# Trimming the expert tile pipeline from the padded tile count to the exact one, with one shared loop helper for all engines

A Trainium2 kernel in raw Bass, reviewed for correctness before it was run.

## The reference

~~~python
import numpy as np
import jax
import jax.numpy as jnp
def _softmax(x, axis=-1):
    return jax.nn.softmax(x, axis=axis)
def _gelu(x):
    return jax.nn.gelu(x, approximate=True)
def _silu(x):
    return jax.nn.silu(x)
def _sigmoid(x):
    return jax.nn.sigmoid(x)
def _layernorm(x, axis=-1, eps=1e-05):
    m = jnp.mean(x, axis=axis, keepdims=True)
    v = jnp.var(x, axis=axis, keepdims=True)
    return (x - m) / jnp.sqrt(v + eps)
def _scatter_add(tgt, idx, src, axis=0):
    return tgt.at[idx].add(src)
def _segment_sum(src, seg, n):
    return jax.ops.segment_sum(src, seg, n)
kernel_name = 'mk_adj_ffn_d1_adj_r2_a7df5e'
def setup_inputs(seed: int=0):
    np.random.seed(seed)
    _w = jnp.asarray
    def _rec_inputs():
        import jax
        import jax.numpy as jnp
        _gk = jax.random.key(seed)
        x = -0.000929 + 1 * jax.random.normal(jax.random.fold_in(_gk, 1), (2048, 128), jnp.float32)
        _w = (1.0 + jnp.arange(2048, dtype=jnp.float32)) ** (-0.5)
        _w = _w / _w.mean()
        _pij = jnp.clip(0.00195312 * _w[:, None] * _w[None, :], 0.0, 1.0)
        _a = jax.random.uniform(jax.random.fold_in(_gk, 2), (2048, 2048)) < _pij
        _a = jnp.logical_or(_a, jnp.eye(2048, dtype=bool))
        _af = _a.astype(jnp.float32)
        adj = _af
        return (x, adj)
    x, adj = _rec_inputs()
    def _L0_gnn_setup():
        import jax, jax.numpy as jnp
        import numpy as np
        ALPHA = 0.2
        NEG_INF = -9000000000000000.0
        LN_EPS = 1e-05
        N = 2048
        IN_F = 128
        OUT_F = 128
        HEADS = 4
        HEAD_DIM = OUT_F // HEADS
        EDGE_PROB = 0.02
        key = jax.random.key(seed)
        kx, ka, kw, kav = jax.random.split(key, 4)
        x = jax.random.normal(kx, (N, IN_F), dtype=jnp.float32)
        adj = jax.random.bernoulli(ka, EDGE_PROB, (N, N)).astype(jnp.float32)
        adj = jnp.maximum(adj, jnp.eye(N, dtype=jnp.float32))
        def xavier(k, shape, gain=1.414):
            fan_in, fan_out = (shape[0], shape[1])
            bound = gain * np.sqrt(6.0 / (fan_in + fan_out))
            return jax.random.uniform(k, shape, jnp.float32, -bound, bound)
        W = xavier(kw, (IN_F, OUT_F))
        a = xavier(kav, (2 * HEAD_DIM, 1))
        gamma = jnp.ones((OUT_F,), dtype=jnp.float32)
        beta = jnp.zeros((OUT_F,), dtype=jnp.float32)
        return {'x': x, 'adj': adj, 'W': W, 'a': a, 'gamma': gamma, 'beta': beta}
    _L0_gnn_all = _L0_gnn_setup()
    _L0_gnn_in = {k: v for k, v in _L0_gnn_all.items() if k in ('W', 'a', 'gamma', 'beta')}
    del _L0_gnn_all
    def _L0_ffn_setup():
        import jax, jax.numpy as jnp
        import numpy as np
        D_MODEL = 128
        N_EXPERTS = 16
        HIDDEN = 256
        SCALE = 0.02
        key = jax.random.key(seed)
        ks = jax.random.split(key, 5)
        x = jax.random.normal(ks[0], (4, 4096, D_MODEL), dtype=jnp.float32)
        gate_w = jax.random.normal(ks[1], (D_MODEL, N_EXPERTS), dtype=jnp.float32) * SCALE
        gate_b = jnp.zeros((N_EXPERTS,), dtype=jnp.float32)
        w1 = jax.random.normal(ks[2], (N_EXPERTS, D_MODEL, HIDDEN), dtype=jnp.float32) * SCALE
        w2 = jax.random.normal(ks[3], (N_EXPERTS, D_MODEL, HIDDEN), dtype=jnp.float32) * SCALE
        w3 = jax.random.normal(ks[4], (N_EXPERTS, HIDDEN, D_MODEL), dtype=jnp.float32) * SCALE
        return {'x': x, 'gate_w': gate_w, 'gate_b': gate_b, 'w1': w1, 'w2': w2, 'w3': w3}
    _L0_ffn_all = _L0_ffn_setup()
    _L0_ffn_in = {k: v for k, v in _L0_ffn_all.items() if k in ('gate_w', 'gate_b', 'w1', 'w2', 'w3')}
    del _L0_ffn_all
    return {'x': x, 'adj': adj, 'L0_gnn_W': _L0_gnn_in['W'], 'L0_gnn_a': _L0_gnn_in['a'], 'L0_gnn_gamma': _L0_gnn_in['gamma'], 'L0_gnn_beta': _L0_gnn_in['beta'], 'L0_ffn_gate_w': _L0_ffn_in['gate_w'], 'L0_ffn_gate_b': _L0_ffn_in['gate_b'], 'L0_ffn_w1': _L0_ffn_in['w1'], 'L0_ffn_w2': _L0_ffn_in['w2'], 'L0_ffn_w3': _L0_ffn_in['w3']}
def reference(x, adj, L0_gnn_W, L0_gnn_a, L0_gnn_gamma, L0_gnn_beta, L0_ffn_gate_w, L0_ffn_gate_b, L0_ffn_w1, L0_ffn_w2, L0_ffn_w3):
    import jax
    import jax.numpy as jnp
    def _L0_gnn_ref(x, adj, W, a, gamma, beta):
        import jax, jax.numpy as jnp
        import numpy as np
        ALPHA = 0.2
        NEG_INF = -9000000000000000.0
        LN_EPS = 1e-05
        N = 2048
        IN_F = 128
        OUT_F = 128
        HEADS = 4
        HEAD_DIM = OUT_F // HEADS
        EDGE_PROB = 0.02
        n = x.shape[0]
        head_dim = a.shape[0] // 2
        heads = W.shape[1] // head_dim
        h = (x @ W).reshape(n, heads, head_dim)
        src = jnp.einsum('nhd,d->nh', h, a[:head_dim, 0])
        dst = jnp.einsum('nhd,d->nh', h, a[head_dim:, 0])
        e = src[:, :, None] + dst.T[None, :, :]
        e = jnp.where(e > 0, e, ALPHA * e)
        mask = adj[:, None, :] > 0
        e = jnp.where(mask, e, NEG_INF)
        attn = jax.nn.softmax(e, axis=-1)
        out = jnp.einsum('nhm,mhd->nhd', attn, h)
        out = out.reshape(n, heads * head_dim)
        mu = jnp.mean(out, axis=-1, keepdims=True)
        var = jnp.var(out, axis=-1, keepdims=True)
        out = (out - mu) / jnp.sqrt(var + LN_EPS) * gamma + beta
        return out
    def _L0_ffn_ref(x, gate_w, gate_b, w1, w2, w3):
        import jax, jax.numpy as jnp
        import numpy as np
        D_MODEL = 128
        N_EXPERTS = 16
        HIDDEN = 256
        SCALE = 0.02
        n_experts = w1.shape[0]
        logits = jnp.einsum('bsd,de->bse', x, gate_w) + gate_b
        probs = jax.nn.softmax(logits, axis=-1)
        top_probs, top_idx = jax.lax.top_k(probs, 2)
        top_probs = top_probs / jnp.sum(top_probs, axis=-1, keepdims=True)
        dispatch = jnp.sum(jax.nn.one_hot(top_idx, n_experts, dtype=x.dtype) * top_probs[..., None], axis=-2)
        h1 = jnp.einsum('bsd,edh->bseh', x, w1)
        h2 = jnp.einsum('bsd,edh->bseh', x, w2)
        hidden = jax.nn.silu(h1) * h2
        expert_out = jnp.einsum('bseh,eho->bseo', hidden, w3)
        return jnp.einsum('bseo,bse->bso', expert_out, dispatch)
    x = x + _L0_gnn_ref(_layernorm(x, axis=-1), adj, L0_gnn_W, L0_gnn_a, L0_gnn_gamma, L0_gnn_beta)
    x = x + _L0_ffn_ref(_layernorm(x, axis=-1)[None], L0_ffn_gate_w, L0_ffn_gate_b, L0_ffn_w1, L0_ffn_w2, L0_ffn_w3)[0]
    return x
_drawn_inputs = setup_inputs
def setup_inputs(seed=0):
    import zlib
    import numpy as np
    out = dict(_drawn_inputs(seed))
    spreads = {'L0_gnn_gamma': (1.0, 0.2), 'L0_gnn_beta': (0.0, 0.1), 'L0_ffn_gate_b': (0.0, 0.8)}
    factors = {'L0_ffn_gate_w': 8.0, 'L0_ffn_w1': 8.0, 'L0_ffn_w2': 8.0, 'L0_ffn_w3': 8.0}
    for name, (base, spread) in spreads.items():
        noise = np.random.default_rng([zlib.crc32(name.encode()), seed]).standard_normal(out[name].shape)
        drawn = base * np.exp(spread * noise) if base else spread * noise
        out[name] = jnp.asarray(drawn.astype(out[name].dtype))
    for name, factor in factors.items():
        out[name] = (out[name] * factor).astype(out[name].dtype)
    return out
~~~

## The kernel before

This version passed the check below.

Parts that the change does not touch are left out, as marked.

~~~python
from contextlib import ExitStack
import concourse.bass as bass
from concourse import mybir
F32 = mybir.dt.float32
BF16 = mybir.dt.bfloat16
I32 = mybir.dt.int32
ALU = mybir.AluOpType
ACT = mybir.ActivationFunctionType
AX = mybir.AxisListType
P = 128
EPS = 1e-5
SHIFT = 60.0
STEEP = 1e20
BIG = 3.0e38
class Chain:
    def __init__(self, engine, sem):
        self.engine, self.sem, self.n = engine, sem, 0
    def post(self, instruction):
        self.n += 1
        instruction.then_inc(self.sem, 1)
    def wait(self):
        self.engine.wait_ge(self.sem, self.n)
# ... lines 23 to 25 left out
RING = 8
class Tile:
    def __init__(self, k, c):
        self.k, self.c = k, c
    def __add__(self, n):
        return Tile(self.k, self.c + n)
    def count(self, n=0):
        return self.k * RING + (self.c + n)
    def round(self, size, n=0):
        return self.k * (RING // size) + (self.c // size + n)
    def known(self):
        return isinstance(self.k, int)
    def within(self, total):
        return not self.known() or 0 <= self.count() < total
def wait_from_first(engine, sem, value):
    if not isinstance(value, int) or value > 0:
        engine.wait_ge(sem, value)
def build(nc, x, adj, w, a, gamma, beta, gate_w, gate_b, w1, w2, w3, out):
    N, D = x.shape
    T = N // P
    HD = a.shape[0] // 2
    H = w.shape[1] // HD
    E, _, F = w1.shape
    C1 = HD + 1
    C2 = 2 * C1
    BLK = 2
    BT = T // BLK
    BW = BT * P
    Q = -(-(2 * T + E - 1) // RING) * RING
    REGION = N + P
    ROW = D + 2
    ADJ = 5
    ADJ_PLACE = [0, 2, 1, 3, 4, 0, 2, 1]
    RS, RZ = 6, 8
    ON_DVE = [3, 7, 11, 15]
    ON_DVE_2 = [[], [], [2, 7], []]
    ON_ACT = [n for n in range(T) if n not in ON_DVE]
    STEPS = [h * T + n for h in range(H) for n in ON_ACT]
    STEPS += [(H + h) * T + n for h in range(H) for n in range(T) if n not in ON_DVE_2[h]]
    FC = F // P
    G = 8
    S0_BEFORE = {0: 6, 16: 9, 32: 12, 48: 15}
    S0_FROM = {0: 7, 8: 8, 16: 10, 24: 11, 32: 13, 40: 14}
    S0_AT = [4, 12, 18, 20, 28, 34, 35, 44, 50, 52]
    DIV_AT, STATS_AT = 20, 36
    CHOOSE_AT, SLOTS_AT = 44, 55
    TR_AT, LOGITS_AT, RANKS_AT = 36, 38, 53
    X1T_AT, ROWS2_AT, WEIGHTS_AT = [40, 41], 46, 50
    DIV2_AT = 63
    xg = nc.dram_tensor("slots", (E * REGION, ROW), F32, kind="Internal").ap()
    yg = nc.dram_tensor("expert_rows", (2 * N, D), F32, kind="Internal").ap()
    yg_v = yg.rearrange("(t p k) d -> p t (k d)", k=2, p=P)
    x_v = x.rearrange("(t p) d -> p t d", p=P)
    out_v = out.rearrange("(t p) d -> p t d", p=P)
    ctx = ExitStack()
    with ctx:
        def sb(name, shape, dt=F32):
            return ctx.enter_context(nc.sbuf_tensor(name, shape, dt))
        def sem(name):
            return ctx.enter_context(nc.semaphore(name))
# ... lines 86 to 91 left out
        HW = D + 2 * H
# ... lines 93 to 95 left out
        def tile_before(tile):
            return max((t for t in range(tile) if adj_slot(t) == adj_slot(tile)), default=None)
        adj_t = [R1[:, 0:N], R1[:, N:2 * N], R1[:, 6144:6144 + N]]
        adj_t += [srcb[:, h, :, :].rearrange("p b n -> p (b n)") for h in range(H - 2, H)]
# ... lines 100 to 168 left out
        banks = ctx.enter_context(nc.psum_tensor("banks", [P, 8, 512], F32))
# ... lines 170 to 259 left out
        slot_f = sb("slot_f", [P, 2, BT])
        slot_i = sb("slot_i", [P, BLK, 2, BT], I32)
        eid_f = sb("eid_f", [1, Q])
        eid = sb("eid", [1, 4 + Q + 4], I32)
        at_f = sb("at_f", [1, Q])
        live = sb("live", [1, Q])
        place = sb("place", [1, Q], I32)
        off_e = sb("off_e", [1, E])
        pad_f = sb("pad_f", [1, E])
        pad_at = sb("pad_at", [1, E], I32)
        block = ctx.enter_context(nc.Block())
        def parts_of(h):
            return [feat[:, h, :, k, :] for k in range(3)], f_pair[h // 2][:, h % 2, :, :, :]
        def times_columns(engine, h):
            _, f = parts_of(h)
            return engine.tensor_tensor(f[:, :, :, 0:HD],
                                        hh[:, :, HD * h:HD * (h + 1)].unsqueeze(2).to_broadcast([P, T, 2, HD]),
                                        f[:, :, :, HD:C1].to_broadcast([P, T, 2, HD]), ALU.mult)
        def write_src(engine, copy, n):
            h, c = divmod(n, 4)
            engine.wait_ge(s_src, n + 1)
            copy(srcb[:, h, c // 2, 512 * (c % 2):512 * (c % 2) + 512], P8[n % 6][:, :]
                 ).then_inc(s_srcs2 if n % 2 else s_srcs, 1)
        def joined(f):
            return f.rearrange("p t b c -> p t (b c)")
        def sums_at(t):
            return S0[:, t, :, :] if isinstance(t, int) else S0[:, bass.ds(t, 1), :, :].rearrange("p a h c -> p (a h) c")
        def numerators(engine, chain, blk, heads):
            of = slice(BT * blk, BT * (blk + 1))
            sums = S0[:, of, heads, :]
            wide = [P, BT, heads.stop - heads.start, C1]
            s1B = s1[blk][:, heads, :, 0:C1].rearrange("p h t c -> p t h c")
            s1D = s1[blk][:, heads, :, C1:C2].rearrange("p h t c -> p t h c")
            chain.post(engine.tensor_tensor(sums, sums, s1D, ALU.subtract))
            chain.post(engine.tensor_tensor(s1B, s1B, eA[:, of, heads].unsqueeze(3).to_broadcast(wide), ALU.mult))
            chain.wait()
            chain.run(engine.tensor_tensor(sums, sums, eC[:, of, heads].unsqueeze(3).to_broadcast(wide), ALU.mult))
            engine.tensor_tensor(sums, sums, s1B, ALU.add).then_inc(s_num, 1)
        def load_a(engine, side):
            engine.wait_ge(s_ablk, 1)
            for h in range(H):
                engine.dma_start(a_blk[HD * h:HD * (h + 1), side * H + h:side * H + h + 1],
                                 a[HD * side:HD * (side + 1), :]).then_inc(s_ald, 16)
        def pad_experts(engine, half):
            engine.wait_ge(s_pads, 1)
            with engine.Fori(half * E // 2, (half + 1) * E // 2) as e:
                at = engine.value_load(pad_at[0:1, bass.ds(e, 1)], min_val=0, max_val=E * REGION - P)
                engine.dma_start(xg[bass.ds(at, P), :], pad_rows[:]).then_inc(s_pad, 16)
        def over_tiles(engine, step):
            for c in range(RING):
                step(Tile(0, c))
            with engine.Fori(1, Q // RING) as k:
                for c in range(RING):
                    step(Tile(k, c))
            for c in range(3):
                step(Tile(Q // RING, c))
        @block.sync
        def _(sp):
            for half_of_x in range(2):
                of = slice(BT * half_of_x, BT * (half_of_x + 1))
                sp.dma_start(x_sb[:, of, :], x_v[:, of, :]).then_inc(s_xld[half_of_x], 16)
            sp.dma_start(w_ext[:, 0:D], w).then_inc(s_wld, 16)
            load_a(sp, 1)
            for tile in range(BT + 2):
                if tile_before(tile) is not None:
                    sp.wait_ge(s_mask, tile_before(tile) + 1)
                sp.dma_start(adj_t[adj_slot(tile)], adj[P * tile:P * (tile + 1), :]).then_inc(s_adj[adj_slot(tile)], 16)
            with sp.Fori(1, BT // 2) as k:
                for r in range(2):
                    sp.wait_ge(s_mask, k * 2 + (BT + r - 1))
                    sp.dma_start(adj_t[adj_slot(BT + r)], adj[bass.ds(k * (2 * P) + P * (BT + r), P), :]
                                 ).then_inc(s_adj[adj_slot(BT + r)], 16)
            sp.wait_ge(s_z, T + H * T)
            sp.wait_ge(s_s0, BT)
            sp.dma_start(x_again, x_v).then_inc(s_xag, 16)
            sp.wait_ge(s_z, T + BLK * H * T)
            sp.wait_ge(s_s0, T)
            sp.wait_ge(s_mtr, 2 * T)
            sp.wait_ge(s_zu, RZ + BLK * H * T)
            sp.dma_start(w12[:, :, 0:F], w1.rearrange("e d f -> d e f")).then_inc(s_w12, 16)
            sp.dma_start(w12[:, :, F:2 * F], w2.rearrange("e d f -> d e f")).then_inc(s_w12, 16)
            sp.dma_start(w3_sb, w3.rearrange("e (c p) o -> p e c o", p=P)).then_inc(s_w3, 16)
            pad_experts(sp, 0)
            sp.wait_ge(s_eid, 1)
            sp.wait_ge(s_pad, 16 * E)
            sp.wait_ge(s_sc, 16 * 2 * T)
            def load_tile(tile):
                at = place[0:1, tile.c:tile.c + 1] if tile.known() else place[0:1, bass.ds(tile.count(), 1)]
                at = sp.value_load(at, min_val=0, max_val=E * REGION - P)
                if not tile.known():
                    sp.wait_ge(s_yst[tile.c % 4], tile.round(4, 1 - RING // 4) * 16)
                sp.dma_start(xg_t[tile.c % RING], xg[bass.ds(at, P), :]).then_inc(s_xg[tile.c % RING], 16)
            for c in range(RING):
                load_tile(Tile(0, c))
            with sp.Fori(1, Q // RING) as k:
                for c in range(RING):
                    load_tile(Tile(k, c))
            for r in range(4):
                sp.wait_ge(s_yst[r], 16 * (Q // 4))
            for g in range(G):
                n = T // G
                sp.dma_start(y_pair[:, n * g:n * (g + 1), :], yg_v[:, n * g:n * (g + 1), :]).then_inc(s_gath[g], 16)
            for g in range(G):
                n = T // G
                sp.wait_ge(s_fin, g + 1)
                sp.dma_start(out_v[:, n * g:n * (g + 1), :], tmp[:, n * g:n * (g + 1), :]).then_inc(s_out, 16)
            sp.wait_ge(s_out, 16 * G)
        @block.gpsimd
        def _(pool):
            g = nc.gpsimd
            chain = Chain(pool, s_pool)
            g.memset(a_blk[:, :], 0.0).then_inc(s_ablk, 1)
            for tile, value in ((ident, 0.0), (neg_half, -0.5), (ones_f, 1.0), (before, 1.0), (ones_b, 1.0),
                                (pad_rows, 0.0), (lt_e, 1.0)):
# ... lines 374 to 380 left out
            chain.post(g.affine_select(out=lt_e[:], in_=lt_e[:], compare_op=ALU.is_gt, fill=0.0, base=0,
                                       pattern=[[1, E], [-1, E]], channel_multiplier=0))
            for tile, step, count, first in ((first_e, -1, E, E), (k128, P, T, 0), (qtile, 1, Q, 0),
                                             (region, REGION, E, 0), (e_row, 1, E, 0)):
                chain.post(g.iota(tile[:], pattern=[[step, count]], base=first, channel_multiplier=0,
                                  allow_small_or_imprecise_dtypes=True))
            chain.post(g.iota(goes_to[:], pattern=[[1, 2], [2 * P, T]], base=0, channel_multiplier=2))
            chain.post(g.iota(pad_rows[:, D:D + 1].bitcast(I32), pattern=[[0, 1]], base=2 * N, channel_multiplier=0))
            chain.run(g.memset(eid[:], 0))
            def root(k, of):
                pool.wait_ge(s_var, k)
                g.tensor_tensor(rstd[:, of], vare[:, of], neg_half[:, of], ALU.pow).then_inc(s_rstd, 1)
            one_block = slice(0, BT)
            root(1, one_block)
            root(2, slice(BT, T))
            pool.wait_ge(s_dloc, 1)
            g.partition_all_reduce(dmax[:], dloc[:], P, bass.bass_isa.ReduceOp.max).then_inc(s_dmax, 1)
            pool.wait_ge(s_exp, 4)
            pool.wait_ge(s_hs, 6)
            for h in range(2, H):
                part, f = parts_of(h)
# ... lines 402 to 406 left out
            def scatter(blk, k, tiles=range(BT)):
                pool.wait_ge(s_slot, blk + 1)
                if k == 0:
                    pool.wait_ge(s_xn, T + BT * (blk + 1))
                    pool.wait_ge(s_rowA, blk + 1)
                    pool.wait_ge(s_wt, 2 * blk + 1)
                else:
                    pool.wait_ge(s_rowB, blk + 1)
                    pool.wait_ge(s_rowC, blk + 1)
                    pool.wait_ge(s_wt, 2 * blk + 2)
                for t in tiles:
                    g.indirect_dma_start(
                        out=xg, out_offset=bass.IndirectOffsetOnAxis(ap=slot_i[:, blk, k, t:t + 1], axis=0),
                        in_=row_k[blk][k][:, t, :], in_offset=None).then_inc(s_sc, 16)
            pool.wait_ge(s_acc, 4 * H)
            pool.wait_ge(s_s0f, 2 + BT)
            pool.wait_ge(s_exp, 6)
            numerators(g, chain, 0, slice(0, H))
            pool.wait_ge(s_xag, 16)
            pool.wait_ge(s_gld, 64)
            g.tensor_tensor(x_again, x_again, bet[:, :].unsqueeze(1).to_broadcast([P, T, D]), ALU.add).then_inc(s_xb, 1)
            g.partition_all_reduce(gcs[:], gw[:], P, bass.bass_isa.ReduceOp.add).then_inc(s_gcs, 1)
            root(3, one_block)
            first, wide = slice(0, BT), [P, BT, D]
            mean_b, rstd_b = (part[:, first].unsqueeze(2).to_broadcast(wide) for part in (mean, rstd))
            chain.run(g.tensor_tensor(normed, gat, mean_b, ALU.subtract))
            chain.run(g.tensor_tensor(normed, normed, gam[:, :].unsqueeze(1).to_broadcast(wide), ALU.mult))
            pool.wait_ge(s_rstd, 3)
            chain.run(g.tensor_tensor(normed, normed, rstd_b, ALU.mult))
            pool.wait_ge(s_xb, 1)
            g.tensor_tensor(x1[:, first, :], normed, x_again[:, first, :], ALU.add).then_inc(s_x1, BT)
            root(4, one_block)
            pool.wait_ge(s_x1, BT)
            row = row_k[0][0][:, :, 0:D]
            chain.run(g.tensor_tensor(row, x1[:, first, :], mean_b, ALU.subtract))
            pool.wait_ge(s_rstd, 4)
            g.tensor_tensor(row, row, rstd_b, ALU.mult).then_inc(s_xn, BT)
            pool.wait_ge(s_acc, 4 * (2 * H - 1))
            pool.wait_ge(s_s0f, 2 + T)
            numerators(g, chain, 1, slice(0, H - 1))
            scatter(0, 0)
            root(5, one_block)
            scatter(0, 1, range(BT // 2))
            root(6, one_block)
            scatter(0, 1, range(BT // 2, BT))
            scatter(1, 0)
            scatter(1, 1)
            with pool.Fori(0, Q // RING) as k:
                for c in range(RING):
                    tile = Tile(k, c)
                    pool.wait_ge(s_ys, tile.count(1))
                    pool.sem_inc(s_turn2, 1)
                    g.indirect_dma_start(
                        out=yg, out_offset=bass.IndirectOffsetOnAxis(ap=xg_t[c][:, D:D + 1].bitcast(I32), axis=0),
                        in_=y_t[c % 4], in_offset=None, bounds_check=2 * N - 1, oob_is_err=False,
                    ).then_inc(s_yst[c % 4], 16)
        @block.scalar
        def _(act):
            s = nc.scalar
            load_a(act, 0)
            for dst, src in ((gam, gamma), (bet, beta), (gb, gate_b)):
                act.dma_start(dst[:], src.partition_broadcast(P)).then_inc(s_gld, 16)
            act.dma_start(gw[:], gate_w).then_inc(s_gld, 16)
            def write_maskT(tile):
                k = tile if isinstance(tile, int) else tile[0]
                for b in range(2):
                    if isinstance(tile, int):
                        act.wait_ge(s_mtr, 2 * tile + b + 1)
                        to = maskT[:, tile // BT, 8 * b:8 * (b + 1), P * (tile % BT):P * (tile % BT + 1)]
                    else:
                        h, r = tile
                        act.wait_ge(s_mtr, h * 4 + (2 * (BT + r) + b + 1))
                        to = maskT[:, 1, 8 * b:8 * (b + 1), bass.ds(h * (2 * P) + P * r, P)]
                    s.copy(to, P8[6 + b].bitcast(BF16).rearrange("p (j i) -> p j i", i=P)).then_inc(s_mT, 1)
            def copy_part(h, k):
# ... lines 482 to 506 left out
            write_maskT(7)
            def step(g):
                unit = STEPS[g]
                blk, h, n = unit // (H * T), unit // T % H, unit % T
# ... lines 511 to 514 left out
            def step_of_loop(h, j):
                last_use = ON_ACT[j - RS] + (0 if j >= RS else -T)
                act.wait_ge(s_z, h * T + (T + last_use + 1))
                act.sem_inc(s_turn, 1)
                s.activation(step_t[j % RS], srcb[:, bass.ds(h, 1), 0, :].rearrange("p a n -> p (a n)"),
                             ACT.Sigmoid, bias=dsteep[:, bass.ds(h, 1), ON_ACT[j]], scale=STEEP).then_inc(s_step, 1)
            act.wait_ge(s_srcs, 2)
            act.wait_ge(s_srcs2, 2)
            act.wait_ge(s_mask, BT)
            for j in range(len(ON_ACT)):
                step(j)
                if j < 6:
                    write_src(act, s.copy, 2 * j + 4)
# ... lines 528 to 534 left out
            act.wait_ge(s_srcs2, 2 * H)
            with act.Fori(1, H) as h:
                for j in range(len(ON_ACT)):
                    step_of_loop(h, j)
                    if j == 2:
# ... lines 540 to 555 left out
            for n in range(H * T):
                if H * T + n in STEPS:
                    step(STEPS.index(H * T + n))
                if n in X1T_AT:
                    write_x1T(0, X1T_AT.index(n))
                if n == ROWS2_AT:
                    second_rows(0)
                if n == WEIGHTS_AT:
                    weights(0)
            write_x1T(1, 0)
            write_x1T(1, 1)
            second_rows(1)
            weights(1)
            pad_experts(act, 1)
            def expert_step(tile):
                p = tile + -1
                if p.within(Q):
                    act.wait_ge(s_hp, p.count(1))
                    wait_from_first(act, s_hid, p.count(-1))
                    s.activation(silu_t[p.c % 2], P8[2 + p.c % 2][:, 0:F], ACT.Silu).then_inc(s_si, 1)
                p = tile + -2
                if p.within(Q):
                    act.wait_ge(s_t2, p.count(1))
                    wait_from_first(act, s_y, p.count(-1))
                    s.copy(hidT_t[p.c % 2], P8[4 + p.c % 2][:, 0:F]).then_inc(s_hT, 1)
            over_tiles(act, expert_step)
        @block.vector
        def _(dve):
            v = nc.vector
            chain = Chain(dve, s_dve)
            run, post = chain.run, chain.post
            def stats(rows_in, first=0):
                for t in range(rows_in.shape[1]):
                    post(v.bn_stats(stat[:, first + t, :], rows_in[:, t, :]))
            def variance(first=0):
                of = slice(first, first + BT)
                chain.wait()
                post(v.tensor_tensor(mean[:, of], stat[:, of, 1], stat[:, of, 4], ALU.add))
                post(v.tensor_tensor(st1[:, of], stat[:, of, 1], stat[:, of, 4], ALU.subtract))
                post(v.tensor_tensor(st2[:, of], stat[:, of, 2], stat[:, of, 5], ALU.add))
                chain.wait()
                post(v.tensor_scalar(mean[:, of], mean[:, of], 0.5, None, ALU.mult))
                post(v.tensor_tensor(st1[:, of], st1[:, of], st1[:, of], ALU.mult))
                post(v.tensor_scalar(st2[:, of], st2[:, of], 1.0 / D, EPS, ALU.mult, ALU.add))
# ... lines 600 to 604 left out
            def mask(tile):
                if isinstance(tile, int):
                    slot, r = adj_slot(tile), tile % 2
                    loads = len([t for t in range(tile + 1) if adj_slot(t) == slot])
                    dve.wait_ge(s_adj[slot], 16 * loads)
                    if tile >= 2:
                        dve.wait_ge(s_mtr, 2 * tile - 2)
                else:
                    h, r = tile
                    slot = adj_slot(BT + r)
                    loads = len([t for t in range(BT + r + 1) if adj_slot(t) == slot])
                    dve.wait_ge(s_adj[slot], h * 16 + 16 * loads)
                    dve.wait_ge(s_mtr, h * 4 + (2 * (BT + r) - 2))
                v.tensor_scalar(mask_t[r], adj_t[slot], 0.0, None, ALU.is_gt).then_inc(s_mask, 1)
            def copy_h(g):
                n = min(3, T - 3 * g)
# ... lines 621 to 651 left out
            for h in range(H):
                v.tensor_scalar(w_src[:, h, :], ones_f, w_ext[:, D + h:D + h + 1], None, ALU.mult).then_inc(s_wext, 1)
            mask(2)
            for g in range(6):
# ... lines 656 to 666 left out
            v.tensor_scalar(dnD[:], dn[:], 0.2, SHIFT, ALU.mult, ALU.add).then_inc(s_dn, 1)
            v.tensor_scalar(dnB[:], dn[:], SHIFT, None, ALU.add).then_inc(s_dn, 1)
            v.tensor_scalar(tmn[:], tt[:], 0.8, 0.0, ALU.mult, ALU.min).then_inc(s_dn, 1)
            v.tensor_scalar(tmn2[:], tt[:], -0.8, 0.0, ALU.mult, ALU.min).then_inc(s_dn, 1)
# ... lines 671 to 683 left out
            def z1(blk, h, n):
                known = isinstance(h, int)
                u = h * T + (blk * H * T + n)
                dve.wait_ge(s_zu, u + 1)
                z0 = maskT[:, blk, n, :]
                if n in (ON_DVE if blk == 0 else ON_DVE_2[h]):
                    src_row = srcb[:, h, blk, :] if known else \
                        srcb[:, bass.ds(h, 1), blk, :].rearrange("p a n -> p (a n)")
                    nd = ndst[:, h, n:n + 1] if known else ndst[:, bass.ds(h, 1), n]
                    v.scalar_tensor_tensor(z_t[n % RZ], src_row, nd, z0, ALU.is_gt, ALU.mult).then_inc(s_z, 1)
                else:
                    g = STEPS.index(u) if known else h * len(ON_ACT) + ON_ACT.index(n)
                    dve.wait_ge(s_step, g + 1)
                    place = g if known else ON_ACT.index(n)
                    v.tensor_tensor(z_t[n % RZ], step_t[place % RS], z0, ALU.mult).then_inc(s_z, 1)
            def s1_sum(blk, h):
                for b in range(4):
                    dve.wait_ge(s_zu, (h + blk * H) * T + (RZ + T))
                    to = s1[blk][:, h, 2 * b:2 * b + 2, :] if isinstance(h, int) else \
                        s1[blk][:, bass.ds(h, 1), 2 * b:2 * b + 2, :].rearrange("p a i c -> p (a i) c")
                    v.tensor_reduce(to, P8[b][:, 0:6 * C2].rearrange("p (i k c) -> p i c k", i=2, k=3),
                                    AX.X, ALU.add).then_inc(s_acc, 1)
# ... lines 706 to 727 left out
                    mask(BT + 1)
            dve.wait_ge(s_srcs, 2 * H)
            dve.wait_ge(s_srcs2, 2 * H)
            dve.wait_ge(s_cut2, 2)
            with dve.Fori(1, H) as h:
                for n in range(T):
                    z1(0, h, n)
                    if n == 2:
                        s1_sum(0, h + -1)
                    if n == 5:
                        mask((h, 0))
                    if n == 6:
                        s0_sum(h * 2 + -2, 0)
                    if n == 10:
                        mask((h, 1))
                    if n == T - 1:
                        s0_sum(h * 2 + -1, 1)
            def per_head(column):
                return column.to_broadcast([P, BT, H, HD])
            def ratios(blk, heads):
                of, width = slice(BT * blk, BT * (blk + 1)), heads.stop - heads.start
                run(v.reciprocal(rden[:, of, heads], S0[:, of, heads, HD]))
                run(v.tensor_tensor(gat.rearrange("p t (h c) -> p t h c", h=H)[:, :, heads, :], S0[:, of, heads, 0:HD],
                                    rden[:, of, heads].unsqueeze(3).to_broadcast([P, BT, width, HD]), ALU.mult))
            def x1_of(blk):
                return x1[:, BT * blk:BT * (blk + 1), :]
            def scaled_attention():
                for t in range(BT):
                    post(v.scalar_tensor_tensor(normed[:, t, :], gat[:, t, :], mean[:, t:t + 1], gam[:, :],
                                                ALU.subtract, ALU.mult))
            def residual(blk):
# ... lines 759 to 767 left out
            def destinations(blk):
                of = slice(BT * blk, BT * (blk + 1))
                v.tensor_copy(row_k[blk][0][:, :, D].bitcast(I32), goes_to[:, 0, of]).then_inc(s_rowA, 1)
                v.tensor_copy(row_k[blk][1][:, :, D].bitcast(I32), goes_to[:, 1, of]).then_inc(s_rowC, 1)
            def centred_logits(blk):
                run(v.tensor_tensor(eq, over_e(mean[:, 0:BT]), gcs[:, :].unsqueeze(1).to_broadcast([P, BT, E]), ALU.mult))
# ... lines 774 to 884 left out
            run(v.tensor_reduce(eid_f[:], cmpq, AX.X, ALU.add))
            run(v.tensor_tensor(hotq, e_row[0:1, :].unsqueeze(1).to_broadcast([1, Q, E]),
                                eid_f[0:1, :].unsqueeze(2).to_broadcast([1, Q, E]), ALU.is_equal))
            run(v.tensor_tensor(hotq, hotq, off_e[0:1, :].unsqueeze(1).to_broadcast([1, Q, E]), ALU.mult))
            post(v.tensor_reduce(at_f[:], hotq, AX.X, ALU.add))
            run(v.tensor_scalar(live[:], eid_f[:], float(E), None, ALU.is_lt))
            post(v.scalar_tensor_tensor(at_f[:], qtile[:], float(P), at_f[:], ALU.mult, ALU.add))
            post(v.tensor_scalar(eid_f[:], eid_f[:], float(E - 1), None, ALU.min))
            chain.wait()
            run(v.tensor_scalar(at_f[:], at_f[:], pad_f[0:1, 0:1], None, ALU.subtract))
            run(v.tensor_tensor(at_f[:], at_f[:], live[:], ALU.mult))
            run(v.tensor_scalar(at_f[:], at_f[:], pad_f[0:1, 0:1], None, ALU.add))
            run(v.tensor_copy(place[:], at_f[:]))
            v.tensor_copy(eid[:, 4:4 + Q], eid_f[:]).then_inc(s_eid, 1)
            def expert_step(tile):
                if tile.within(Q):
                    dve.wait_ge(s_t1, tile.count(1))
                    wait_from_first(dve, s_hp, tile.count(-3))
                    v.tensor_copy(xgT_t[tile.c % 4], P8[tile.c % 2][:, 0:P]).then_inc(s_xgT, 1)
                p = tile + -1
                if p.within(Q):
                    dve.wait_ge(s_si, p.count(1))
                    wait_from_first(dve, s_t2, p.count(-1))
                    v.tensor_tensor(hid_t[p.c % 2], silu_t[p.c % 2], P8[2 + p.c % 2][:, F:2 * F],
                                    ALU.mult).then_inc(s_hid, 1)
                p = tile + -3
                if p.within(Q):
                    dve.wait_ge(s_y, p.count(1))
                    wait_from_first(dve, s_yst[p.c % 4], p.round(4) * 16)
                    v.tensor_scalar(y_t[p.c % 4], P8[6 + p.c % 2][:, 0:D], xg_t[p.c % RING][:, D + 1:D + 2], None,
                                    ALU.mult).then_inc(s_ys, 1)
            over_tiles(dve, expert_step)
            n = T // G
            for g in range(G):
                part = slice(n * g, n * (g + 1))
                dve.wait_ge(s_gath[g], 16)
                run(v.tensor_tensor(tmp[:, part, :], y_pair[:, part, 0:D], y_pair[:, part, D:2 * D], ALU.add))
                v.tensor_tensor(tmp[:, part, :], tmp[:, part, :], x1[:, part, :], ALU.add).then_inc(s_fin, 1)
        @block.tensor
        def _(pe):
            mm, tp = nc.tensor.matmul, nc.tensor.transpose
            pe.wait_ge(s_wld, 16)
            pe.wait_ge(s_const, 1)
            tp(P8[4][:, 0:P], w_ext[:, 0:D], ident[:]).then_inc(s_wT, 1)
            def transpose_mask(tile):
                for b in range(2):
                    if isinstance(tile, int):
# ... lines 932 to 956 left out
            def s0_products(tile, r, j_tiles):
                if j_tiles[0] == 0:
                    pe.wait_ge(s_s0f, tile + 1)
                blk = tile // BT if isinstance(tile, int) else 0
                rows = slice(P * (tile % BT), P * (tile % BT + 1)) if isinstance(tile, int) else bass.ds(tile * P, P)
                for j in j_tiles:
                    last = mm(P8[4 + r][:, 0:3 * H * C1], maskT[:, blk, j, rows],
# ... lines 964 to 968 left out
            def z1_products(blk, h, n):
                u = h * T + (blk * H * T + n)
                pe.wait_ge(s_z, u + (T + 1))
                known = isinstance(h, int)
                moving = feat[:, h, n, :, :].rearrange("p k c -> p (k c)") if known else \
                    feat[:, bass.ds(h, 1), n, :, :].rearrange("p a k c -> p (a k c)")
                for i in range(BT):
# ... lines 976 to 1044 left out
            def ranks(blk):
                pe.wait_ge(s_M, blk + 1)
                first = BT * blk
                mm(P8[7][:, 0:BT * E], before[:], Mb[:, first:first + BT, :].rearrange("p t e -> p (t e)"),
                   start=True, stop=False)
                for t in range(first + BT - 1):
                    to = max(t + 1 - first, 0)
                    last = mm(P8[7][:, E * to:BT * E].rearrange("p (t e) -> p t e", e=E), ones_b[:],
                              Mb[:, t:t + 1, :].to_broadcast([P, BT - to, E]), start=False, stop=(t == first + BT - 2))
                last.then_inc(s_rank, 1)
            pe.wait_ge(s_mT, 2 * T)
# ... lines 1056 to 1073 left out
            ranks(1)
            for t in range(T):
                last = mm(P8[5][:, 0:E], ones_b[:], Mb[:, t, :], start=(t == 0), stop=(t == T - 1))
            last.then_inc(s_rank, 1)
            pe.wait_ge(s_w12, 32)
            pe.wait_ge(s_w3, 16)
            pe.wait_ge(s_eid, 1)
            experts = [pe.alloc_register(f"expert{n}") for n in range(8)]
            def load_experts(tile):
                at = slice(tile.count(), tile.count(8)) if tile.known() else bass.ds(tile.count(), 8)
                pe.load(experts, eid[0:1, at])
            def expert_of(n):
                return pe.snap(experts[n], min_val=0, max_val=E - 1)
            load_experts(Tile(0, 0))
            def expert_step(tile):
                if tile.within(Q):
                    r = tile.c % RING
                    pe.wait_ge(s_xg[r], tile.round(RING, 1) * 16)
                    wait_from_first(pe, s_xgT, tile.count(-1))
                    tp(P8[tile.c % 2][:, 0:P], xg_t[r][:, 0:D], ident[:]).then_inc(s_t1, 1)
                p = tile + -1
                if p.within(Q):
                    e = expert_of(3 + tile.c % 4)
                    pe.wait_ge(s_xgT, p.count(1))
                    wait_from_first(pe, s_hid, p.count(-1))
                    mm(P8[2 + p.c % 2][:, :], xgT_t[p.c % 4], R1[:, bass.ds(e * (2 * F), 2 * F)],
                       start=True, stop=True).then_inc(s_hp, 1)
                if (tile + -3).within(Q):
                    e = expert_of(1 + tile.c % 4)
                if tile.c % 4 == 3:
                    load_experts(tile + 1)
                p = tile + -2
                if p.within(Q):
                    pe.wait_ge(s_hid, p.count(1))
                    wait_from_first(pe, s_hT, p.count(-1))
                    for c in range(FC):
                        last = tp(P8[4 + p.c % 2][:, P * c:P * (c + 1)], hid_t[p.c % 2][:, P * c:P * (c + 1)], ident[:])
                    last.then_inc(s_t2, 1)
                p = tile + -3
                if p.within(Q):
                    pe.wait_ge(s_hT, p.count(1))
                    wait_from_first(pe, s_ys, p.count(-1))
                    for c in range(FC):
                        last = mm(P8[6 + p.c % 2][:, 0:D], hidT_t[p.c % 2][:, P * c:P * (c + 1)],
                                  w3_all[:, bass.ds(e * (FC * D) + c * D, D)], start=(c == 0), stop=(c == FC - 1))
                    last.then_inc(s_y, 1)
            over_tiles(pe, expert_step)
_INS = ["x", "adj", "L0_gnn_W", "L0_gnn_a", "L0_gnn_gamma", "L0_gnn_beta", "L0_ffn_gate_w", "L0_ffn_gate_b",
        "L0_ffn_w1", "L0_ffn_w2", "L0_ffn_w3"]
def kernel(**inputs):
    import numpy as np
    import concourse.bacc as bacc
    from concourse.bass_utils import run_bass_kernel_spmd
    nc = bacc.Bacc("TRN2", target_bir_lowering=False, num_devices=1)
    arrays, args = {}, []
    for name in _INS:
        array = np.ascontiguousarray(inputs[name])
        arrays[name] = array
        args.append(nc.dram_tensor(name, array.shape, F32, kind="ExternalInput").ap())
    out = nc.dram_tensor("out", inputs["x"].shape, F32, kind="ExternalOutput").ap()
    build(nc, *args, out)
    got = run_bass_kernel_spmd(nc, [arrays], core_ids=[0])
    return got.results[0]["out"]
~~~

## The change

The routing can produce at most `2 * T + E - 1` = 47 expert tiles, but the pipeline ran 48 because its loops were rounded up to the ring of eight. The change introduces `TILES` and lets `over_tiles` run a static first ring, a dynamic loop over the middle rings, and a static tail that holds the leftover tiles plus each engine's drain steps. The loads on SP and the result scatters on Pool now use the same helper. One whole padding tile of work is saved, and the queue arrays keep their rounded length `Q`.

~~~diff
--- before.py
+++ after.py
@@ -50,9 +50,10 @@
     C2 = 2 * C1
     BLK = 2
     BT = T // BLK
     BW = BT * P
-    Q = -(-(2 * T + E - 1) // RING) * RING
+    TILES = 2 * T + E - 1
+    Q = -(-TILES // RING) * RING
     REGION = N + P
     ROW = D + 2
     ADJ = 5
     ADJ_PLACE = [0, 2, 1, 3, 4, 0, 2, 1]
@@ -304,16 +305,16 @@
             engine.wait_ge(s_pads, 1)
             with engine.Fori(half * E // 2, (half + 1) * E // 2) as e:
                 at = engine.value_load(pad_at[0:1, bass.ds(e, 1)], min_val=0, max_val=E * REGION - P)
                 engine.dma_start(xg[bass.ds(at, P), :], pad_rows[:]).then_inc(s_pad, 16)
-        def over_tiles(engine, step):
+        def over_tiles(engine, step, after):
             for c in range(RING):
                 step(Tile(0, c))
-            with engine.Fori(1, Q // RING) as k:
+            with engine.Fori(1, TILES // RING) as k:
                 for c in range(RING):
                     step(Tile(k, c))
-            for c in range(3):
-                step(Tile(Q // RING, c))
+            for c in range(TILES % RING + after):
+                step(Tile(TILES // RING, c))
         @block.sync
         def _(sp):
             for half_of_x in range(2):
                 of = slice(BT * half_of_x, BT * (half_of_x + 1))
@@ -345,18 +346,14 @@
             sp.wait_ge(s_sc, 16 * 2 * T)
             def load_tile(tile):
                 at = place[0:1, tile.c:tile.c + 1] if tile.known() else place[0:1, bass.ds(tile.count(), 1)]
                 at = sp.value_load(at, min_val=0, max_val=E * REGION - P)
-                if not tile.known():
+                if not tile.known() or tile.count() >= RING:
                     sp.wait_ge(s_yst[tile.c % 4], tile.round(4, 1 - RING // 4) * 16)
                 sp.dma_start(xg_t[tile.c % RING], xg[bass.ds(at, P), :]).then_inc(s_xg[tile.c % RING], 16)
-            for c in range(RING):
-                load_tile(Tile(0, c))
-            with sp.Fori(1, Q // RING) as k:
-                for c in range(RING):
-                    load_tile(Tile(k, c))
+            over_tiles(sp, load_tile, 0)
             for r in range(4):
-                sp.wait_ge(s_yst[r], 16 * (Q // 4))
+                sp.wait_ge(s_yst[r], 16 * len(range(r, TILES, 4)))
             for g in range(G):
                 n = T // G
                 sp.dma_start(y_pair[:, n * g:n * (g + 1), :], yg_v[:, n * g:n * (g + 1), :]).then_inc(s_gath[g], 16)
             for g in range(G):
@@ -450,17 +447,18 @@
             root(6, one_block)
             scatter(0, 1, range(BT // 2, BT))
             scatter(1, 0)
             scatter(1, 1)
-            with pool.Fori(0, Q // RING) as k:
-                for c in range(RING):
-                    tile = Tile(k, c)
-                    pool.wait_ge(s_ys, tile.count(1))
+            def scatter_results(tile):
+                c = tile.c % RING
+                pool.wait_ge(s_ys, tile.count(1))
+                if not tile.known():
                     pool.sem_inc(s_turn2, 1)
-                    g.indirect_dma_start(
-                        out=yg, out_offset=bass.IndirectOffsetOnAxis(ap=xg_t[c][:, D:D + 1].bitcast(I32), axis=0),
-                        in_=y_t[c % 4], in_offset=None, bounds_check=2 * N - 1, oob_is_err=False,
-                    ).then_inc(s_yst[c % 4], 16)
+                g.indirect_dma_start(
+                    out=yg, out_offset=bass.IndirectOffsetOnAxis(ap=xg_t[c][:, D:D + 1].bitcast(I32), axis=0),
+                    in_=y_t[c % 4], in_offset=None, bounds_check=2 * N - 1, oob_is_err=False,
+                ).then_inc(s_yst[c % 4], 16)
+            over_tiles(pool, scatter_results, 0)
         @block.scalar
         def _(act):
             s = nc.scalar
             load_a(act, 0)
@@ -568,18 +566,18 @@
             weights(1)
             pad_experts(act, 1)
             def expert_step(tile):
                 p = tile + -1
-                if p.within(Q):
+                if p.within(TILES):
                     act.wait_ge(s_hp, p.count(1))
                     wait_from_first(act, s_hid, p.count(-1))
                     s.activation(silu_t[p.c % 2], P8[2 + p.c % 2][:, 0:F], ACT.Silu).then_inc(s_si, 1)
                 p = tile + -2
-                if p.within(Q):
+                if p.within(TILES):
                     act.wait_ge(s_t2, p.count(1))
                     wait_from_first(act, s_y, p.count(-1))
                     s.copy(hidT_t[p.c % 2], P8[4 + p.c % 2][:, 0:F]).then_inc(s_hT, 1)
-            over_tiles(act, expert_step)
+            over_tiles(act, expert_step, 3)
         @block.vector
         def _(dve):
             v = nc.vector
             chain = Chain(dve, s_dve)
@@ -739,9 +737,9 @@
                     if n == 6:
                         s0_sum(h * 2 + -2, 0)
                     if n == 10:
                         mask((h, 1))
-                    if n == T - 1:
+                    if n == 15:
                         s0_sum(h * 2 + -1, 1)
             def per_head(column):
                 return column.to_broadcast([P, BT, H, HD])
             def ratios(blk, heads):
@@ -896,25 +894,25 @@
             run(v.tensor_scalar(at_f[:], at_f[:], pad_f[0:1, 0:1], None, ALU.add))
             run(v.tensor_copy(place[:], at_f[:]))
             v.tensor_copy(eid[:, 4:4 + Q], eid_f[:]).then_inc(s_eid, 1)
             def expert_step(tile):
-                if tile.within(Q):
+                if tile.within(TILES):
                     dve.wait_ge(s_t1, tile.count(1))
                     wait_from_first(dve, s_hp, tile.count(-3))
                     v.tensor_copy(xgT_t[tile.c % 4], P8[tile.c % 2][:, 0:P]).then_inc(s_xgT, 1)
                 p = tile + -1
-                if p.within(Q):
+                if p.within(TILES):
                     dve.wait_ge(s_si, p.count(1))
                     wait_from_first(dve, s_t2, p.count(-1))
                     v.tensor_tensor(hid_t[p.c % 2], silu_t[p.c % 2], P8[2 + p.c % 2][:, F:2 * F],
                                     ALU.mult).then_inc(s_hid, 1)
                 p = tile + -3
-                if p.within(Q):
+                if p.within(TILES):
                     dve.wait_ge(s_y, p.count(1))
                     wait_from_first(dve, s_yst[p.c % 4], p.round(4) * 16)
                     v.tensor_scalar(y_t[p.c % 4], P8[6 + p.c % 2][:, 0:D], xg_t[p.c % RING][:, D + 1:D + 2], None,
                                     ALU.mult).then_inc(s_ys, 1)
-            over_tiles(dve, expert_step)
+            over_tiles(dve, expert_step, 3)
             n = T // G
             for g in range(G):
                 part = slice(n * g, n * (g + 1))
                 dve.wait_ge(s_gath[g], 16)
@@ -1085,40 +1083,40 @@
             def expert_of(n):
                 return pe.snap(experts[n], min_val=0, max_val=E - 1)
             load_experts(Tile(0, 0))
             def expert_step(tile):
-                if tile.within(Q):
+                if tile.within(TILES):
                     r = tile.c % RING
                     pe.wait_ge(s_xg[r], tile.round(RING, 1) * 16)
                     wait_from_first(pe, s_xgT, tile.count(-1))
                     tp(P8[tile.c % 2][:, 0:P], xg_t[r][:, 0:D], ident[:]).then_inc(s_t1, 1)
                 p = tile + -1
-                if p.within(Q):
+                if p.within(TILES):
                     e = expert_of(3 + tile.c % 4)
                     pe.wait_ge(s_xgT, p.count(1))
                     wait_from_first(pe, s_hid, p.count(-1))
                     mm(P8[2 + p.c % 2][:, :], xgT_t[p.c % 4], R1[:, bass.ds(e * (2 * F), 2 * F)],
                        start=True, stop=True).then_inc(s_hp, 1)
-                if (tile + -3).within(Q):
+                if (tile + -3).within(TILES):
                     e = expert_of(1 + tile.c % 4)
                 if tile.c % 4 == 3:
                     load_experts(tile + 1)
                 p = tile + -2
-                if p.within(Q):
+                if p.within(TILES):
                     pe.wait_ge(s_hid, p.count(1))
                     wait_from_first(pe, s_hT, p.count(-1))
                     for c in range(FC):
                         last = tp(P8[4 + p.c % 2][:, P * c:P * (c + 1)], hid_t[p.c % 2][:, P * c:P * (c + 1)], ident[:])
                     last.then_inc(s_t2, 1)
                 p = tile + -3
-                if p.within(Q):
+                if p.within(TILES):
                     pe.wait_ge(s_hT, p.count(1))
                     wait_from_first(pe, s_ys, p.count(-1))
                     for c in range(FC):
                         last = mm(P8[6 + p.c % 2][:, 0:D], hidT_t[p.c % 2][:, P * c:P * (c + 1)],
                                   w3_all[:, bass.ds(e * (FC * D) + c * D, D)], start=(c == 0), stop=(c == FC - 1))
                     last.then_inc(s_y, 1)
-            over_tiles(pe, expert_step)
+            over_tiles(pe, expert_step, 3)
 _INS = ["x", "adj", "L0_gnn_W", "L0_gnn_a", "L0_gnn_gamma", "L0_gnn_beta", "L0_ffn_gate_w", "L0_ffn_gate_b",
         "L0_ffn_w1", "L0_ffn_w2", "L0_ffn_w3"]
 def kernel(**inputs):
     import numpy as np
~~~

## The check

The check is the build for the chip, then a run in the instruction-level simulator with its race detector on. The run must end, and the outputs must be finite and agree with the reference within bounds. The ways it can end:

A. it passes
B. a data race: two accesses to the same memory (SBUF, PSUM or DRAM) that nothing orders, a PSUM bank conflict among them
C. a semaphore race: a wait that different increments can meet, or an increment or clear that is not ordered with a wait and can change what the wait sees
D. deadlock or hang: instructions wait on each other for ever, whether the build finds the cycle, the simulator stops, or the run times out
E. NaN or inf turns up in an output or on the way
F. wrong values: finite, but they differ from the reference by more than the check allows
G. a read of memory that was never written or still holds another tile's data, or an access out of bounds
H. the build refuses the kernel: no space, an operand or instruction that the hardware rules do not allow, or a check of the builder such as low-precision accumulation
I. the chip stops the program with an error

## The review, before the run

**Trip counts.** With T = 16 and E = 16, `TILES` = 47 and `Q` = 48. `over_tiles` runs `Tile(0, 0..7)`, then k = 1..4 (tiles 8..39), then `Tile(5, c)`. The tail is c = 0..6 for SP and Pool (tiles 40..46) and c = 0..9 for PE, ACT and DVE. The tail tiles have an integer k, so `known()` is true for them. Before the change, the only known tiles that SP ever saw had k = 0.

**Least trusted place: `load_tile`.** Its address line is unchanged: `at = place[0:1, tile.c:tile.c + 1] if tile.known() else place[0:1, bass.ds(tile.count(), 1)]`. Using `tile.c` as the queue position is right only for k = 0. For `Tile(5, 0)` it reads `place[0]` and not `place[40]`; for `Tile(5, 6)` it reads `place[6]` and not `place[46]`. The neighbouring guard was adapted (`or tile.count() >= RING`), but the index was not.

Consequences:
- Tiles 40..46 reload the slot rows of tiles 0..6, including their destination column D and weight column D+1.
- PE takes the expert from `eid[0:1, at]` with `tile.count()`, so it uses the experts of tiles 40..46. A dead tile is clamped to expert 15 by `float(E - 1)`.
- Pool scatters through `xg_t[c][:, D:D + 1]`, so the correct rows of tiles 0..6 in `yg` are overwritten by another expert's output. Up to 7 × 128 = 896 of the 4096 expert rows are involved, far beyond any rounding tolerance.
- The true tiles 40..46 are never loaded. The live count is the sum of the ceilings of count/128, between 32 and 47 and typically near 40. With 40 or fewer, the lost tiles are only padding and every output stays finite. With more, some `yg` rows are never written and the load into `y_pair` would read NaN.

**Is the double write to `yg` a race?** Tile 40's load waits `s_yst[0]` ≥ (10 − 1)·16 = 144, meaning tiles 0, 4, .., 32 have landed. Tile 40 then goes through `s_xg`, PE, DVE and `s_ys` before its scatter. Since 40 is a multiple of 4, tiles 41..46 meet tiles 1..6 on the same semaphores. The writes are ordered, so the result is a wrong overwrite and not a race.

**Ring reuse.** `xg_t[0]` for tile 40 was last used by tile 32, which the 144 covers. Tile 44 waits 160, covering tile 36. `y_t` is guarded by `wait_from_first(dve, s_yst[p.c % 4], p.round(4) * 16)`, so at most one scatter per semaphore is in flight. Safe.

**Final counts.** `len(range(r, TILES, 4))` is 12, 12, 12, 11, which matches 47 scatters. Safe.

**Drain steps.** At c = 7 tile 47 is excluded and p = 46 gets its first matmul. At c = 8 the second transpose of tile 46 runs, and at c = 9 its final matmul. ACT and DVE use the same `within(TILES)` limits, so every producer and consumer runs 47 times. No hang found.

**Expert registers.** The load at c = 3 reads columns 44..51 and the load at c = 7 reads 48..55 of the 56 in `eid`. At c = 9, `expert_of(2)` is column 50, which is tile 46 with the lead of four. Safe.

**Pool.** `c = tile.c % RING` and `tile.count(1)` are right for static tiles. Dropping `sem_inc(s_turn2, 1)` there leaves immediate waits before an indirect DMA, a form the earlier `scatter` already uses. Safe.

**PSUM.** The bank parities `p.c % 2` and their waits are unchanged; RING is even, so the static tail continues them. Safe.

**`n == 15`.** Equal to `T - 1` here.

The build has no reason to object: `place[0:1, 0:1]` is a legal read of a written element. The failure should surface only at the comparison; NaN is the main alternative, if more than 40 tiles are live.

A 2%, B 3%, C 1%, D 2%, E 23%, F 62%, G 5%, H 1%, I 1%.

Forecast: F.

## The result

The version gave wrong values.

~~~text
output 0 (2048, 128): relative error 6.039e-01 (under 2e-2 is asked for); farthest at (113, 8): 4.510988235473633 for -26.716381072998047
~~~

## The repair

A later version passed the same check. Against the failing version:

~~~diff
--- before.py
+++ after.py
@@ -339,19 +339,19 @@
             sp.wait_ge(s_zu, RZ + BLK * H * T)
             sp.dma_start(w12[:, :, 0:F], w1.rearrange("e d f -> d e f")).then_inc(s_w12, 16)
             sp.dma_start(w12[:, :, F:2 * F], w2.rearrange("e d f -> d e f")).then_inc(s_w12, 16)
             sp.dma_start(w3_sb, w3.rearrange("e (c p) o -> p e c o", p=P)).then_inc(s_w3, 16)
             pad_experts(sp, 0)
             sp.wait_ge(s_eid, 1)
             sp.wait_ge(s_pad, 16 * E)
             sp.wait_ge(s_sc, 16 * 2 * T)
             def load_tile(tile):
-                at = place[0:1, tile.c:tile.c + 1] if tile.known() else place[0:1, bass.ds(tile.count(), 1)]
+                at = place[0:1, tile.count():tile.count(1)] if tile.known() else place[0:1, bass.ds(tile.count(), 1)]
                 at = sp.value_load(at, min_val=0, max_val=E * REGION - P)
                 if not tile.known() or tile.count() >= RING:
                     sp.wait_ge(s_yst[tile.c % 4], tile.round(4, 1 - RING // 4) * 16)
                 sp.dma_start(xg_t[tile.c % RING], xg[bass.ds(at, P), :]).then_inc(s_xg[tile.c % RING], 16)
             over_tiles(sp, load_tile, 0)
             for r in range(4):
                 sp.wait_ge(s_yst[r], 16 * len(range(r, TILES, 4)))
             for g in range(G):
                 n = T // G
~~~

## Why

**The fault.** `over_tiles(sp, load_tile, 0)` hands SP static tiles that do not belong to the first ring. With `TILES` = 47 and `RING` = 8, the helper steps `Tile(0, 0..7)`, then k = 1..4 in the loop, then `Tile(5, 0..6)`, which are queue positions 40 to 46. These last tiles have an integer `k`, so `known()` is true. `load_tile` then takes the branch `place[0:1, tile.c:tile.c + 1]`.

That index leaves out `k * RING`. `Tile(5, c)` reads `place[c]` where it should read `place[40 + c]`. In the version before, SP's only static tiles were `Tile(0, c)`, where `tile.c` and `tile.count()` are the same number.

**How the wrong values come about.**
- The load for position 40 + c brings in the slot rows of tile c again, with its node data, its weight in column `D + 1` and its destination row in column `D`.
- PE chooses the expert by `tile.count()` in `load_experts`, so it uses the expert of position 40 + c. If that position is dead, `float(E - 1)` clamps the expert to 15.
- Pool scatters through `xg_t[c][:, D:D + 1].bitcast(I32)`, so the result lands on the `yg` rows that tile c had already filled correctly.
- The waits order the second write after the first, so the wrong one stays. SP then loads `y_pair`, and DVE adds the wrong rows into the output.

A dead position should have loaded a pad region, whose destination `2 * N` is dropped by `bounds_check=2 * N - 1, oob_is_err=False`. With the wrong index it scattered over real rows instead. Seven tiles of 128 slots give at most 896 of the 4096 expert rows. The reported relative error of 6.039e-01, with 4.51 against -26.72 at (113, 8), fits whole expert rows being replaced rather than a precision loss.

**Why the output was finite.** A live tile at position 40 or later would never have been loaded, and its `yg` rows would never have been written. Such memory holds NaN in the simulator. The error is a finite number, so it is likely that at most 40 tiles were live for these inputs. The live count was not printed, so this is an inference.

**The repair.** Its one changed line replaces the slice by `place[0:1, tile.count():tile.count(1)]`. For k = 0 this is the same slice as before. For `Tile(5, 6)` it is `place[0:1, 46:47]`, inside the `Q` = 48 entries. Each tail load now agrees with the expert that PE selects, and the destination that Pool reads comes with those same rows. The rows are the right ones, so this cures the fault and does not merely silence the check.

**What has nothing to do with it.** The repaired version keeps every other line of the change and passes. That clears `TILES`, the guard `or tile.count() >= RING`, the final waits with `len(range(r, TILES, 4))`, `scatter_results` with its conditional `sem_inc`, the `within(TILES)` limits and `if n == 15`.

**Not settled.** No run shows which expert positions 40 to 46 used, or which of tiles 0 to 6 held expert rows of output row 113.

## On a chip

Yes: the code bakes the wrong `place` index into the program, so a chip would load the same wrong rows and overwrite good results with no error raised. With inputs that make more than 40 tiles live, some `yg` rows would also be read without ever having been written. This rests on the code alone; no chip run is shown.

## The review in hindsight

The review named the cause and the letter. The deciding step was to list the values of `Tile` that reach `load_tile` under the new helper and put one into the unchanged line: "For `Tile(5, 0)` it reads `place[0]` and not `place[40]`". It then followed the wrong rows through the expert choice and the destination column, and used the `s_yst` wait of 144 to rule out a race between the two scatters. That separated wrong values from a data race.

One weak point remains. The choice between F and E hung on the number of live tiles, and the review wrote "typically near 40" without showing the arithmetic. Sixteen experts that each round up by about half a tile add about 8 to the 32 full tiles, which puts the mean right at the boundary. The review names more than 40 live tiles as the way to NaN, but it does not show how that gives 23% for E.

## What to carry to other kernels

When a helper begins to pass an object in a new form, such as a static tile with k = 5 reaching a function whose static tiles always had k = 0, put the new values into every branch that tests that form. Here a ring-slot index may use `tile.c` modulo the ring's size, where that size divides `RING`, but positions in a whole queue must use the full count. Semaphore counts and waits can all balance while one engine works on a different item from the others, so check separately that every engine derives the same item from the same tile.
